# A change to a kernel

A Trainium2 kernel in raw Bass. Each change is traced through the code before it is run; then its result is given, and at the end why.

## The inputs

From the reference program:

~~~python
kernel_name = 'mk_decoder_preln_d4_seqx_r4_ed7d3e'
~~~

The reference program's inputs, by name, type and shape:

~~~text
x: float32 [16, 128, 256]
ctx_1024: float32 [16, 128, 256]
mask_BxS2_bf1: bool [16, 128]
L0_attn_Wq: float32 [768, 256]
L0_attn_bq: float32 [768]
L0_attn_gq: float32 [16]
L0_attn_bq_ln: float32 [16]
L0_attn_keys: float32 [32, 64, 16]
L0_attn_values: float32 [32, 64, 32]
L0_attn_Wres: float32 [32, 16]
L0_attn_bres: float32 [32]
L0_attn_Wmem: float32 [64, 32]
L0_attn_bmem: float32 [64]
L0_attn_Wo: float32 [256, 1024]
L0_attn_g_out: float32 [256]
L0_attn_b_out: float32 [256]
L0_xattn_Wk: float32 [256, 256]
L0_xattn_Wv: float32 [256, 256]
L0_xattn_bv: float32 [256]
L0_xattn_Wq: float32 [256, 256]
L0_xattn_bq: float32 [256]
L0_xattn_Wo: float32 [256, 256]
L0_xattn_bo: float32 [256]
L0_ffn_router_weight: float32 [32, 256]
L0_ffn_router_bias: float32 [32]
L0_ffn_gate_w: float32 [32, 128, 256]
L0_ffn_up_w: float32 [32, 128, 256]
L0_ffn_down_w: float32 [32, 256, 128]
L0_ffn_shared_gate_w: float32 [256, 256]
L0_ffn_shared_up_w: float32 [256, 256]
L0_ffn_shared_down_w: float32 [256, 256]
L1_attn_W_in: float32 [256, 1024]
L1_attn_conv_w: float32 [512, 1, 4]
L1_attn_conv_b: float32 [512]
L1_attn_W_xproj: float32 [512, 33]
L1_attn_W_dt: float32 [1, 512]
L1_attn_b_dt: float32 [512]
L1_attn_A_log: float32 [512, 16]
L1_attn_D: float32 [512]
L1_attn_W_out: float32 [512, 256]
L1_attn_norm_w: float32 [256]
L1_xattn_gm: float32 [256]
L1_xattn_bm: float32 [256]
L1_xattn_gl: float32 [256]
L1_xattn_bl: float32 [256]
L1_xattn_Wq: float32 [256, 1024]
L1_xattn_Wk: float32 [256, 1024]
L1_xattn_Wv: float32 [256, 1024]
L1_xattn_Wo: float32 [1024, 256]
L1_ffn_kernel: bfloat16 [256, 256]
L1_ffn_input_scale: float32 [1]
L1_ffn_kernel_scale: float32 [1]
L1_ffn_bias: bfloat16 [256]
L2_attn_Wq: float32 [256, 256]
L2_attn_Wk: float32 [256, 256]
L2_attn_Wv: float32 [256, 256]
L2_xattn_Wq: float32 [256, 256]
L2_xattn_bq: float32 [256]
L2_xattn_Wk: float32 [256, 256]
L2_xattn_bk: float32 [256]
L2_xattn_Wv: float32 [256, 256]
L2_xattn_bv: float32 [256]
L2_xattn_Wo: float32 [256, 256]
L2_xattn_bo: float32 [256]
L2_ffn_gate_W: float32 [256, 8]
L2_ffn_gate_b: float32 [8]
L2_ffn_W1: float32 [8, 256, 1024]
L2_ffn_b1: float32 [8, 1024]
L2_ffn_W2: float32 [8, 1024, 256]
L2_ffn_b2: float32 [8, 256]
L3_attn_w_in: float32 [256, 256]
L3_attn_b_in: float32 [256]
L3_attn_conv_w: float32 [256, 256, 3]
L3_attn_conv_b: float32 [256]
L3_attn_A_log: float32 [256, 16]
L3_attn_D: float32 [256]
L3_attn_w_B: float32 [16, 256]
L3_attn_b_B: float32 [16]
L3_attn_w_C: float32 [16, 256]
L3_attn_b_C: float32 [16]
L3_attn_w_d1: float32 [16, 256]
L3_attn_b_d1: float32 [16]
L3_attn_w_d2: float32 [256, 16]
L3_attn_b_d2: float32 [256]
L3_attn_w_out: float32 [256, 256]
L3_attn_b_out: float32 [256]
L3_xattn_Wq: float32 [256, 256]
L3_xattn_bq: float32 [256]
L3_xattn_Wkv: float32 [256, 512]
L3_xattn_bkv: float32 [512]
L3_xattn_Wproj: float32 [256, 256]
L3_xattn_bproj: float32 [256]
L3_ffn_wi: float32 [1024, 256]
L3_ffn_bi: float32 [1024]
L3_ffn_wo: float32 [256, 1024]
L3_ffn_bo: float32 [256]
L3_ffn_lora_A: float32 [8, 16, 256]
L3_ffn_lora_B: float32 [8, 1024, 16]
L3_ffn_gate_w: float32 [8, 256]
L3_ffn_gate_b: float32 [8]
~~~

## The kernel

This version passes the check below. Parts that the changes do not touch are left out, as marked.

~~~python
from contextlib import ExitStack
import numpy as np
import concourse.bass as bass
from concourse import mybir
F32 = mybir.dt.float32
BF16 = mybir.dt.bfloat16
FP8 = mybir.dt.float8e4
U32 = mybir.dt.uint32
U8 = mybir.dt.uint8
ALU = mybir.AluOpType
ACT = mybir.ActivationFunctionType
AX = mybir.AxisListType
P = 128
# ... lines 14 to 18 left out
GT = GROUP * P
BANK = 512
# ... lines 21 to 23 left out
class Signal:
    def __init__(self, totals, sem, num, per):
        self.totals, self.sem, self.num, self.per, self.base = totals, sem, num, per, totals.get(num, 0)
    def up(self, by=1):
        self.totals[self.num] = self.totals.get(self.num, 0) + by
        return self.sem, by
    def at(self, turn, part=None):
        return self.sem, self.base + turn * self.per + (self.per if part is None else part + 1)
class Fills:
    def __init__(self, s, name, banks, by):
        self.banks, self.by = banks, by
        self.full = s.flag(name + "_full")
        self.gone = {e: s.flag(f"{name}_emptied_{e}") for e in sorted(set(by))}
    def bank(self, n):
        return self.banks[n % len(self.banks)]
    def filled(self, n):
        return self.full.at(n)
    def done(self, n):
        return self.gone[self.by[n % len(self.by)]].up()
    def emptied(self, n):
        e = self.by[n % len(self.by)]
        rounds, left = divmod(n, len(self.by))
        return self.gone[e].at(rounds * self.by.count(e) + self.by[:left + 1].count(e) - 1)
    def before(self, n):
        return [self.emptied(n - len(self.banks))] if n >= len(self.banks) else []
class Planned(Fills):
    def __init__(self, s, name, banks, plan):
        super().__init__(s, name, banks, [e for _, e in plan])
        self.number = {what: n for n, (what, _) in enumerate(plan)}
    def __getitem__(self, what):
        return self.number[what]
class Core:
    def __init__(self, nc, ctx, W):
        self.nc, self.ctx, self.W = nc, ctx, W
        self.twins = [ctx.enter_context(nc.psum_tensor(f"bank{n}", [P, 2, BANK], F32)) for n in range(4)]
        self.banks = [twin[:, n, :] for twin in self.twins for n in range(2)]
# ... lines 60 to 71 left out
        at = self.low
# ... lines 73 to 84 left out
        self.tiles, self.loads = {}, 0
# ... lines 86 to 88 left out
        at = self.c.low if self.side == "low" else self.c.high - self.size
# ... lines 90 to 108 left out
class Stage:
    def __init__(self, c, name, low=0, high=0):
        self.c, self.name = c, name
        self.at, self.end = c.low + low, c.high - high
        self.sems = []
    def sb(self, name, shape, dt=F32):
        at = self.at
# ... lines 116 to 118 left out
    def flag(self, name, per=1):
# ... lines 120 to 122 left out
        return Signal(self.c.totals, sem, num, per)
# ... lines 124 to 139 left out
        self.sums, self.moments = s.flag(name + "_sums"), s.flag(name + "_moments")
# ... lines 141 to 180 left out
def one_head(c, s, w, name, cross):
# ... lines 182 to 186 left out
    qT, kT = [s.sb(f"qT{n}", [P, KC, GT]) for n in range(2)], [s.sb(f"kT{n}", [P, KC, GT]) for n in range(2)]
    v = [s.sb(f"v{n}", [P, GROUP, D]) for n in range(2)]
    prob, pT, oT = s.sb("prob", [P, GROUP, P]), s.sb("pT", [P, GROUP, P]), s.sb("oT", [P, KC, GT])
# ... lines 190 to 192 left out
    front = Fills(s, "front", c.banks[0:4], "av")
# ... lines 194 to 198 left out
    flat = lambda t: t[:, :, :].rearrange("p b k -> p (b k)")
    row = lambda n: X[:, n, :]
# ... lines 201 to 299 left out
    def scalar(what, g):
# ... lines 301 to 311 left out
        elif what in ("qk0", "qk1"):
# ... lines 313 to 315 left out
            if cross:
                act.activation(qT[g % 2][:, m, :], front.bank(n)[:, :], ACT.Identity, bias=bqs[:, m:m + 1], scale=D ** -0.5).then_inc(*front.done(n))
            else:
                act.activation(qT[g % 2][:, m, :], front.bank(n)[:, :], ACT.Copy, scale=D ** -0.5).then_inc(*front.done(n))
# ... lines 320 to 332 left out
        elif what == "flip" and not cross:
# ... lines 334 to 337 left out
            act.copy(flat(pT), late.bank(n)[:, :]).then_inc(*late.done(n))
# ... lines 339 to 342 left out
    def vector(what, g):
# ... lines 344 to 386 left out
        elif what == "flip" and cross:
# ... lines 388 to 391 left out
            dve.tensor_copy(flat(pT), late.bank(n)[:, :]).then_inc(*late.done(n))
# ... lines 393 to 436 left out
def many_heads(c, s, w, name, heads=16, hd=16):
# ... lines 438 to 444 left out
    one = s.sb("one", [P, 2, 2 * hd])
    prob = [[s.sb(f"prob{n}{j}", [P, 4, P]) for j in range(4)] for n in range(2)]
    pT = [[s.sb(f"pT{n}{j}", [P, 4, P]) for j in range(4)] for n in range(2)]
# ... lines 448 to 452 left out
    row = lambda n: X[:, n, :]
# ... lines 454 to 481 left out
    score = [Fills(s, f"score{j}", [c.banks[j]], "a") for j in range(4)]
    flip = Fills(s, "flip", c.banks[4:6], "av")
    mix = Fills(s, "mix", c.banks[6:7], "v")
    def tensor(what, n):
# ... lines 486 to 523 left out
        elif what == "score":
# ... lines 525 to 529 left out
            for j in range(4):
                for gone in score[j].before(n):
                    pe.wait_ge(*gone)
            for m in range(KC):
                for parity in range(2):
                    for j in range(4):
                        at, strip = 2 * m + parity, slice(32 * j, 32 * j + 32)
                        t = pe.matmul(score[j].bank(n)[:, at * P:(at + 1) * P], q[g % 2][parity][strip, m, cols], kT[g % 2][strip, m, cols],
                                      start=True, stop=True)
                        if at == 3:
                            t.then_inc(*score[j].full.up())
        elif what == "flip":
# ... lines 542 to 544 left out
            pe.wait_ge(*score[j].emptied(u))
# ... lines 546 to 548 left out
        elif what == "mix":
# ... lines 550 to 552 left out
            if b == 0:
                pe.wait_ge(*side.emptied(side["value", 2 * g]))
                pe.wait_ge(*side.emptied(side["value", 2 * g + 1]))
# ... lines 556 to 559 left out
            for m in range(KC):
                for total in range(2):
                    cols = slice((2 * total + m) * P, (2 * total + m + 1) * P)
                    for parity in range(2):
                        for j in range(4):
                            weight = one[:, parity, :] if total else v[g % 2][:, b, 8 * m + 2 * j + parity, :]
                            t = pe.matmul(mix.bank(n)[32 * j:32 * j + 32, cols], weight, pT[n % 2][j][:, 2 * m + parity, :],
# ... lines 567 to 576 left out
    def empty_turn(engine, copy, n):
        g, k = divmod(n, 4)
        at = side["turn", n]
        if g:
            engine.wait_ge(*side.filled(side["value", 2 * g - 1]))
        engine.wait_ge(*side.filled(at))
        copy((xT if k < KC else cT)[:, k % KC, :], side.bank(at)[:, :]).then_inc(*side.done(at))
    def empty_value(engine, copy, n):
        g, half = divmod(n, 2)
        at = side["value", n]
        engine.wait_ge(*side.filled(at))
        made = side.bank(at)[:, :].rearrange("p (b h r e) -> p b h r e", b=2, r=2, e=hd)
        to = v[g % 2][:, 2 * half:2 * half + 2, :, :].rearrange("p b (h r) e -> p b h r e", r=2)
        for b in range(2):
            for parity in range(2):
                t = copy(to[:, b, :, parity, parity * hd:parity * hd + hd], made[:, b, :, parity, :])
        t.then_inc(*side.done(at))
    def empty_flip(engine, copy, n):
# ... lines 595 to 598 left out
        copy(pT[u % 2][j][:, :, :].rearrange("p i k -> p (i k)"), flip.bank(n)[:, :]).then_inc(*flip.done(n))
    def scalar(what, n):
# ... lines 601 to 604 left out
        elif what == "q":
# ... lines 606 to 608 left out
            for parity in range(2):
                t = act.activation(q[g % 2][parity][:, m, :], side.bank(at)[:, :], ACT.Identity, bias=bq[:, parity, m:m + 1], scale=mask[:, parity:parity + 1])
            t.then_inc(*side.done(at))
        elif what == "value" and n % 2 == 0:
            empty_value(act, act.copy, n)
        elif what == "soft":
            for j in range(4):
# ... lines 616 to 618 left out
                for i in range(4):
                    t = act.activation(prob[n % 2][j][:, i, :], score[j].bank(n)[:, i * P:(i + 1) * P], ACT.Exp, bias=top[:, j, i:i + 1])
                t.then_inc(*score[j].done(n))
        elif what == "flip" and n % 2 == 0:
            empty_flip(act, act.copy, n)
    def vector(what, n):
        if what == "begin":
# ... lines 626 to 632 left out
            for parity in range(2):
                dve.memset(one[:, parity, parity * hd:(parity + 1) * hd], 1.0)
            t = dve.tensor_scalar(mask[:, :], mask[:, :], hd ** -0.5, None, ALU.mult)
# ... lines 636 to 655 left out
        elif what == "value" and n % 2:
            empty_value(dve, dve.tensor_copy, n)
        elif what == "soft":
            for j in range(4):
                dve.wait_ge(*score[j].filled(n))
                dve.tensor_reduce(top[:, j, :], score[j].bank(n)[:, :].rearrange("p (i k) -> p i k", i=4), AX.X, ALU.max, negate=True).then_inc(*topped.up())
# ... lines 662 to 690 left out
def perceiver(c, s, w, name, heads=16, hd=64):
    nc, X = c.nc, c.X
    pe, act, dve, pool = nc.tensor, nc.scalar, nc.vector, nc.gpsimd
    HB, UNITS = 8, 4 * NSEQ
# ... lines 695 to 700 left out
    qT, kT = [s.sb(f"qT{n}", [P, HB, P]) for n in range(2)], [s.sb(f"kT{n}", [P, HB, 2 * P]) for n in range(2)]
    v = [s.sb(f"v{n}", [P, 2, heads * hd]) for n in range(2)]
    masked, prob = [s.sb(f"masked{n}", [P, 4, 2 * P]) for n in range(2)], [s.sb(f"prob{n}", [P, 4, 2 * P]) for n in range(3)]
    low, total, inv = s.sb("low", [P, 2, 4]), s.sb("total", [P, 3, 4]), s.sb("inv", [P, 3, 4])
    pT = [s.sb(f"pT{n}", [P, 2, 2, P]) for n in range(4)]
# ... lines 706 to 710 left out
    row = lambda n: X[:, n, :]
    def order():
# ... lines 713 to 721 left out
        for i in range(UNITS + 4):
# ... lines 723 to 730 left out
            if i < UNITS:
                yield "score", i
# ... lines 733 to 748 left out
    side = Planned(s, "side", c.banks[7:8], [(step, emptier[step[0]][step[1] % len(emptier[step[0]])]) for step in order() if step[0] in emptier])
    score = [Fills(s, f"score{j}", c.banks[2 * j:2 * j + 2], "v") for j in range(2)]
    flip = Fills(s, "flip", c.banks[4:6], "av")
    def tensor(what, n):
# ... lines 753 to 791 left out
        elif what == "v":
            a, part = divmod(n, 4)
            half, cols = part // 2, slice(part % 2 * BANK, (part % 2 + 1) * BANK)
# ... lines 795 to 800 left out
        elif what == "score":
# ... lines 802 to 805 left out
            for j in range(2):
                for gone in score[j].before(n):
                    pe.wait_ge(*gone)
            for i in range(2):
                m = 2 * part + i
                for j in range(2):
                    strip = slice(j * hd, (j + 1) * hd)
                    t = pe.matmul(score[j].bank(n)[:, i * 2 * P:(i + 1) * 2 * P], qT[a % 2][strip, m, :], kT[a % 2][strip, m, :], start=True, stop=True)
                    if i == 1:
                        t.then_inc(*score[j].full.up())
# ... lines 816 to 824 left out
        elif what == "mix":
# ... lines 826 to 833 left out
            for i in range(2):
                m, cols = 2 * part + i, slice((2 * (part % 2) + i) * P, (2 * (part % 2) + i + 1) * P)
                for half in range(2):
                    for j in range(2):
                        h = 2 * m + j
                        t = pe.matmul(c.banks[6][j * hd:(j + 1) * hd, cols], v[a % 2][:, half, h * hd:(h + 1) * hd], pT[(2 * n + i) % 4][:, half, j, :],
# ... lines 840 to 851 left out
        at = side["k", n]
# ... lines 853 to 856 left out
        at = side["v", n]
# ... lines 858 to 861 left out
    def empty_flip(engine, copy, n):
# ... lines 863 to 865 left out
        copy(pT[n % 4][:, :, :, :].rearrange("p a j k -> p (a j k)"), flip.bank(n)[:, :]).then_inc(*flip.done(n))
    def scalar(what, n):
        if what == "begin":
            act.wait_ge(*w.ready)
        elif what == "turn":
            at = side[what, n]
            act.wait_ge(*side.filled(at))
            for k in range(KC):
                for part in range(2):
                    t = act.activation(kvT[n % 2][:, k, part * P:(part + 1) * P], side.bank(at)[:, (2 * k + part) * P:(2 * k + part + 1) * P], ACT.Identity,
                                       bias=w["affine"][:, 2 * part + 1, k:k + 1], scale=w["affine"][:, 2 * part, k:k + 1])
            t.then_inc(*side.done(at))
        elif what == "q":
# ... lines 879 to 881 left out
            act.activation(qT[a % 2][:, 4 * half:4 * half + 4, :].rearrange("p m t -> p (m t)"), side.bank(at)[:, :], ACT.Copy,
                           scale=-hd ** -0.5).then_inc(*side.done(at))
# ... lines 884 to 887 left out
        elif what == "soft":
            for j in range(2):
                if n >= 3 and j == 0:
                    act.wait_ge(*flip.filled(2 * (n - 3) + 1))
                act.wait_ge(*score[j].emptied(n))
                for i in range(2):
                    h = 2 * i + j
                    t = act.activation(prob[n % 3][:, h, :], masked[n % 2][:, h, :], ACT.Exp, bias=low[:, n % 2, h:h + 1], scale=-1.0,
# ... lines 896 to 899 left out
        elif what == "mix" and n % 2:
# ... lines 901 to 904 left out
            act.copy(oT[a % 2][:, 4 * pair:4 * pair + 4, :].rearrange("p m t -> p (m t)"), c.banks[6][:, :]).then_inc(*unmixed.up())
    def vector(what, n):
        if what == "begin":
            dve.wait_ge(*w.ready)
            flat = hide[:, :, :].rearrange("p b k -> p (b k)")
            dve.tensor_copy(flat, w["keep"][:, :]).then_inc(*hid.up())
# ... lines 911 to 913 left out
            dve.tensor_scalar(flat, flat, 0.0, 1e30, ALU.is_equal, ALU.mult).then_inc(*begun.up())
# ... lines 915 to 938 left out
        elif what == "soft":
            if n % 4 == 0:
                dve.wait_ge(*side.emptied(side["hide", n // 4]))
            for j in range(2):
                if n >= 2 and j == 0:
                    dve.wait_ge(*softened.at(n - 2))
                dve.wait_ge(*score[j].filled(n))
                for i in range(2):
                    h = 2 * i + j
                    t = dve.tensor_tensor_reduce(masked[n % 2][:, h, :], score[j].bank(n)[:, i * 2 * P:(i + 1) * 2 * P], hidden[n // 4 % 2][:, :], 1.0, 3e38,
                                                 ALU.add, ALU.min, low[:, n % 2, h:h + 1])
                t.then_inc(*score[j].done(n))
# ... lines 951 to 977 left out
class Scan:
    def __init__(self, c, s, w, name, units, banks, ybanks, drive):
# ... lines 980 to 984 left out
        self.spread = Fills(s, "spread", banks, "va")
# ... lines 986 to 1036 left out
    def scalar(self, what, N, dt, A, ready):
        act, n = self.c.nc.scalar, N % 16
        if what == "spread":
# ... lines 1040 to 1043 left out
            for m in range(2):
                t = act.activation(self.decay[N % 2][:, m, :], dt[:, m, :], ACT.Exp, scale=A[:, m, n:n + 1])
# ... lines 1046 to 1050 left out
    def vector(self, what, N, dtx, ready):
# ... lines 1052 to 1060 left out
        elif what == "scan":
            flat = lambda t: t[:, :, :].rearrange("p m t -> p (m t)")
# ... lines 1063 to 1066 left out
            dve.tensor_tensor_scan(flat(self.state[N % 3]), flat(self.decay[N % 2]), flat(self.drive), 0.0, ALU.mult, ALU.add).then_inc(*self.scanned.up())
# ... lines 1068 to 1079 left out
def mamba(c, s, w, name, taps=4):
# ... lines 1081 to 1091 left out
    scan = Scan(c, s, w, name, 2 * NGROUP, c.banks[4:6], c.banks[0:2], c.twins[1])
# ... lines 1093 to 1097 left out
    row = lambda n: X[:, n, :]
# ... lines 1099 to 1117 left out
    side = Planned(s, "side", c.banks[6:8], [(step, emptier[step[0]]) for step in order() if step[0] in emptier])
# ... lines 1119 to 1165 left out
    def scalar(what, n):
# ... lines 1167 to 1170 left out
        elif what == "apply":
            act.wait_ge(*norm.normed.at(n))
            for b in range(GROUP):
                t = act.activation(row(GROUP * n + b), row(GROUP * n + b), ACT.Identity, bias=back[:, b:b + 1], scale=grow[:, b:b + 1])
            t.then_inc(*moved.up())
        elif what == "turn":
# ... lines 1177 to 1181 left out
            act.activation(xT[:, k, :], side.bank(at)[:, :], ACT.Copy, scale=w["norm_w"][:, k:k + 1]).then_inc(*side.done(at))
# ... lines 1183 to 1196 left out
        elif what == "silu":
            act.wait_ge(*convolved.at(4 * n + 3))
            act.wait_ge(*side.emptied(side["gate", 4 * n + 3]))
            flat = lambda t: t[:, :, :].rearrange("p m t -> p (m t)")
            act.activation(flat(xc[n % 2]), flat(xc[n % 2]), ACT.Silu).then_inc(*silued.up())
            act.activation(flat(z[n % 2]), flat(z[n % 2]), ACT.Silu).then_inc(*shaped.up())
            act.preload_act_table_set(EXP_AND_LN)
        elif what == "delta":
            at = side[what, n]
            act.wait_ge(*side.filled(at))
            for half in range(2):
                if n >= 2 and half == 0:
                    act.wait_ge(*scan.scanned.at(16 * (2 * (n - 2) + 1) + 15))
                for m in range(2 * half, 2 * half + 2):
                    scale, bias = w["w_dt"][:, m:m + 1], w["cols"][:, m, taps + 1:taps + 2]
                    act.activation(dt[n % 2][:, m, :], side.bank(at)[:, :], ACT.Relu, bias=bias, scale=scale)
                    t = act.activation(soft[:, m, :], side.bank(at)[:, :], ACT.Abs, bias=bias, scale=scale)
                t.then_inc(*softened.up()) if half == 0 else t.then_inc(*side.done(at))
        elif what == "step":
            g, half = divmod(n, 2)
            flat = halves(soft, half).rearrange("p m t -> p (m t)")
            act.wait_ge(*side.emptied(side["delta", g]))
            act.activation(flat, flat, ACT.Exp, scale=-1.0).then_inc(*stepped.up())
            act.wait_ge(*stepped.at(n))
            act.activation(flat, flat, ACT.Ln, bias=1.0).then_inc(*placed.up())
# ... lines 1222 to 1325 left out
def sequence_ssm(c, s, w, name, taps=3, rank=16):
# ... lines 1327 to 1339 left out
    scan = Scan(c, s, w, name, NGROUP, c.banks[4:6], c.banks[0:2], c.twins[1])
# ... lines 1341 to 1344 left out
    sums, moments, cshift, croot, cback = s.flag("csums"), s.flag("cmoments"), s.flag("cshift"), s.flag("croot"), s.flag("cback")
    finished, shaped = s.flag("finished"), s.flag("shaped")
    row = lambda n: X[:, n, :]
    by_sequence = lambda t: t.rearrange("p (b t) -> p b t", b=GROUP)
    flat = lambda t: t[:, :, :].rearrange("p m t -> p (m t)")
# ... lines 1350 to 1365 left out
    side = Planned(s, "side", c.banks[6:8], [(step, emptier[step[0]]) for step in order() if step[0] in emptier])
# ... lines 1367 to 1427 left out
    def scalar(what, n):
# ... lines 1429 to 1432 left out
        elif what == "apply":
            act.wait_ge(*norm.normed.at(n))
            for b in range(GROUP):
                t = act.activation(row(GROUP * n + b), row(GROUP * n + b), ACT.Identity, bias=back[:, b:b + 1], scale=grow[:, b:b + 1])
# ... lines 1437 to 1444 left out
        elif what == "silu":
            if n >= 2:
                act.wait_ge(*side.filled(side["out", 2 * (n - 2) + 1]))
            for m in range(KC):
                at = side["conv", 2 * n + m]
                act.wait_ge(*cback.at(2 * n + m))
                for b in range(GROUP):
                    cut = slice(b * P, (b + 1) * P)
                    t = act.activation(h[n % 2][:, m, cut], side.bank(at)[:, cut], ACT.Silu, bias=cmr[m][:, b:b + 1], scale=crs[m][:, b:b + 1])
# ... lines 1454 to 1459 left out
        elif what == "delta":
# ... lines 1461 to 1465 left out
            act.activation(dt[g % 2][:, m, :], side.bank(at)[:, :], ACT.Relu, bias=w["cols"][:, m, 2:3])
            act.activation(soft[:, m, :], side.bank(at)[:, :], ACT.Abs, bias=w["cols"][:, m, 2:3]).then_inc(*side.done(at))
        elif what == "step":
            act.wait_ge(*side.emptied(side["delta", 2 * n + 1]))
            act.activation(flat(soft), flat(soft), ACT.Exp, scale=-1.0).then_inc(*stepped.up())
            act.wait_ge(*stepped.at(n))
            act.activation(flat(soft), flat(soft), ACT.Ln, bias=1.0).then_inc(*placed.up())
# ... lines 1473 to 1628 left out
def lora(c, s, w, name, experts=8, ff=1024, rank=16):
# ... lines 1630 to 1642 left out
    row = lambda n: X[:, n, :]
# ... lines 1644 to 1667 left out
    side = Planned(s, "side", c.banks[4:6], [(step, emptier[step[0]][step[1] % len(emptier[step[0]])]) for step in order() if step[0] in emptier])
    base, change = Fills(s, "base", c.banks[0:2], "a"), Fills(s, "change", c.banks[2:4], "v")
    out = Fills(s, "out", c.banks[6:8], "v")
    def tensor(what, n):
# ... lines 1672 to 1697 left out
        elif what == "up":
            g, m = divmod(n, FC)
            cols = slice(m * P, (m + 1) * P)
# ... lines 1701 to 1721 left out
        at = side["turn", n]
# ... lines 1723 to 1726 left out
    def scalar(what, n):
# ... lines 1728 to 1734 left out
        elif what == "up":
# ... lines 1736 to 1742 left out
            act.activation(h1[:, m, :], base.bank(n)[:, :], ACT.Relu, bias=w["bi"][:, m:m + 1]).then_inc(*base.done(n))
# ... lines 1744 to 1844 left out
def fp8_linear(c, s, w, name):
# ... lines 1846 to 1859 left out
    turn, out = Fills(s, "turn", c.banks[0:4], "a"), Fills(s, "out", c.banks[4:8], "a")
    row = lambda n: X[:, n, :]
# ... lines 1862 to 1905 left out
    def scalar(what, n):
        if what == "begin":
            act.wait_ge(*begun.at(1))
        elif what == "quantize":
            size, scale, value = quantized_from(n)
# ... lines 1911 to 1914 left out
            act.activation(pick[:, 0:size], value, ACT.Abs, scale=scale).then_inc(*sized.up())
# ... lines 1916 to 1927 left out
        elif what == "out":
# ... lines 1929 to 1932 left out
            act.activation(yb[g % 2][:, b, :], out.bank(n)[:, 0:D], ACT.Copy, scale=prod[:, 0:1]).then_inc(*out.done(n))
    def vector(what, n):
# ... lines 1935 to 1947 left out
        elif what == "quantize":
            size, scale, value = quantized_from(n)
# ... lines 1950 to 1955 left out
            dve.tensor_scalar(small8[n % 2][:, 0:size], value, scale, None, ALU.mult, saturate=False).then_inc(*cast.up())
            dve.tensor_scalar(big8[:, 0:size], value, scale, 0.5, ALU.mult, ALU.mult, saturate=False).then_inc(*spilled.up())
# ... lines 1958 to 1980 left out
class Lists:
    def __init__(self, c, s, w, side, hot, one, experts, picks, tiles):
        self.c, self.w, self.side, self.hot, self.one = c, w, side, hot, one
        self.experts, self.picks, self.tiles = experts, picks, tiles
        E, cols = experts, NSEQ * picks
        self.held, self.full = s.sb("held", [P, NSEQ + 1, E]), s.sb("full", [P, E, NSEQ])
        self.counts, self.first, self.row0 = s.sb("counts", [P, E]), s.sb("first", [P, E + 1]), s.sb("row0", [P, E])
        self.slot, self.at, self.pos, self.tile = s.sb("slot", [P, NSEQ, E]), s.sb("at", [P, cols]), s.sb("pos", [P, cols]), s.sb("tile", [P, cols])
        self.marks, self.lane, self.token = s.sb("marks", [P, tiles]), s.sb("lane", [P, 1]), s.sb("token", [P, NSEQ])
        self.spot, self.mine = [s.sb(f"spot{n}", [P, P]) for n in range(4)], [s.sb(f"mine{n}", [P, picks, tiles]) for n in range(4)]
# ... lines 1991 to 1994 left out
    def order(self):
# ... lines 1996 to 1998 left out
        for b in range(NSEQ):
            yield "mine", b
# ... lines 2001 to 2020 left out
    def tensor(self, what, n):
# ... lines 2022 to 2036 left out
        elif what == "list":
# ... lines 2038 to 2042 left out
            for j in range(self.picks):
# ... lines 2044 to 2046 left out
                t = pe.matmul(side.bank(at)[:, 0:self.tiles], self.spot[col % 4][:, :], self.mine[n % 4][:, j, :], start=col == 0, stop=last)
                t.then_inc(*(side.full if last else self.listing).up())
    def vector(self, what, n):
# ... lines 2050 to 2088 left out
        elif what == "mine":
# ... lines 2090 to 2092 left out
            dve.tensor_tensor(self.mine[n % 4][:, :, :], self.marks[:, :].unsqueeze(1).broadcast_to(wide),
# ... lines 2094 to 2108 left out
def memory_attention(c, s, w, name, slots=48, kdim=16, nkeys=64, hd=64, chunks=6, per=8, pairs=4):
    nc, X = c.nc, c.X
    pe, act, dve, pool = nc.tensor, nc.scalar, nc.vector, nc.gpsimd
    UNITS, RING = chunks * NSEQ, 6
    norm, last = Norm(c, s, "norm", rows=1), Norm(c, s, "last", rows=1)
    kn, kbd, vw = s.sb("kn", [P, 16]), s.sb("kbd", [P, pairs, pairs * P]), s.sb("vw", [P, 16, P])
    wr, wr1, brow = s.sb("wr", [P, per, hd]), s.sb("wr1", [P, hd]), s.sb("brow", [P, 2, hd])
    mean, bmean, eights, least = s.sb("mean", [P, KC, slots]), s.sb("bmean", [P, slots]), s.sb("eights", [P, hd]), s.sb("least", [P, 1])
    xh, xT = [s.sb(f"xh{n}", [P, D]) for n in range(3)], s.sb("xT", [P, KC, P])
    q, sq, qv = s.sb("q", [P, slots, kdim]), s.sb("sq", [P, slots, kdim]), s.sb("qv", [P, slots])
    qT = [s.sb(f"qT{n}", [P, chunks, P]) for n in range(2)]
    t = [s.sb(f"t{n}", [P, 2, per, nkeys]) for n in range(RING)]
    top, low = [s.sb(f"top{n}", [P, per, 8]) for n in range(2)], [s.sb(f"low{n}", [P, per, 8]) for n in range(2)]
    tot, base = [s.sb(f"tot{n}", [P, per]) for n in range(2)], [s.sb(f"base{n}", [P, per]) for n in range(2)]
    pT, neg = [s.sb(f"pT{n}", [P, pairs, P]) for n in range(2)], [s.sb(f"neg{n}", [P, BANK]) for n in range(2)]
    fk, fq = [s.sb(f"fk{n}", [P, 8, P]) for n in range(2)], [s.sb(f"fq{n}", [P, 8, P]) for n in range(2)]
    fv, sm = [s.sb(f"fv{n}", [P, 2 * per, hd]) for n in range(2)], [[s.sb(f"sm{j}{n}", [P, 4, P]) for n in range(2)] for j in range(2)]
# ... lines 2126 to 2129 left out
    negated, kept, inverted = (s.flag(k) for k in ("negated", "kept", "inverted"))
    centred, stored = s.flag("centred"), s.flag("stored", 3)
    row = lambda n: X[:, n, :]
    flat = lambda a: a.rearrange("p s k -> p (s k)")
    feature = lambda n: (n // chunks) * 4 + (0, 1, None, None, 2, 3)[n % chunks]
    value = lambda n: n % chunks in (2, 3)
    def order():
        def front(a):
            return [("norm", a), ("stats", a + 1), ("xturn", a), ("query", 2 * a), ("query", 2 * a + 1), ("square", a), ("scale", a), ("qturn", 2 * a), ("qturn", 2 * a + 1)]
# ... lines 2139 to 2145 left out
        yield "res", 0
# ... lines 2147 to 2150 left out
        yield "score", 0
        for n in range(UNITS + 4):
            if n % chunks == 0 and n // chunks + 1 < NSEQ:
                ahead = front(n // chunks + 1)
            if n + 1 < UNITS:
# ... lines 2156 to 2158 left out
                yield "score", n + 1
# ... lines 2160 to 2169 left out
            if ahead:
                yield ahead.pop(0)
            if n < UNITS:
                yield "spare", n
            if behind:
                yield behind.pop(0)
            if 0 <= n - 4 < UNITS:
                yield "recall", n - 4
                if (n - 4) % chunks == chunks - 1:
                    yield from behind
                    behind = attend((n - 4) // chunks)
            if ahead:
                yield ahead.pop(0)
            if n < UNITS:
                yield "total", n
# ... lines 2185 to 2192 stand in the diff
                     "pair": [(("pair", 2 * n + j), "v") for j in range(2)], "mix": [(("num", n), "v"), (("den", n), "a")], "out": [(("out", n), "v")]}.get(what, [])
    side = Planned(s, "side", c.banks[6:8], attended)
    def tensor(what, n):
        if (what, n) in front.number:
            at = front[what, n]
            for gone in front.before(at):
                pe.wait_ge(*gone)
        if (what, n) in side.number and what != "pair":
            to = side[what, n]
            for gone in side.before(to):
                pe.wait_ge(*gone)
        if what == "begin":
            pe.wait_ge(*w.ready)
        elif what == "keys":
            pe.wait_ge(*keyed.at(0))
            for j in range(pairs):
                m = pe.transpose(side.bank(to)[:, j * P:(j + 1) * P], w["keys"][:, n * pairs + j, :], c.ident[:, :])
            m.then_inc(*side.full.up())
        elif what == "vals":
            for j in range(pairs):
                m = pe.matmul(side.bank(to)[:, j * P:(j + 1) * P], w["vals"][:, n * pairs + j, :], w["wmem2"][:, :], start=True, stop=True)
            m.then_inc(*side.full.up())
        elif what in ("res", "bres"):
            pe.matmul(side.bank(to)[:, 0:hd], w["wres" if what == "res" else "bres"][:, :], w["wmem"][:, :], start=True, stop=True).then_inc(*side.full.up())
        elif what == "xturn":
# ... lines 2218 to 2221 left out
        elif what == "query":
# ... lines 2223 to 2226 left out
            pe.wait_ge(*front.emptied(front["xturn", a]))
            for k in range(KC):
                m = pe.matmul(front.bank(at)[:, 0:hi - lo], xT[:, k, :], w["wq"][:, k, lo:hi], start=k == 0, stop=k == KC - 1)
            m.then_inc(*front.full.up())
        elif what == "qturn":
            a, half = divmod(n, 2)
            pe.wait_ge(*scaled.at(a))
            for i, ch in enumerate(range(4) if half == 0 else (4, 5)):
                m = pe.transpose(front.bank(at)[:, i * P:(i + 1) * P], flat(q[:, :, :])[:, ch * P:(ch + 1) * P], c.ident[:, :])
            m.then_inc(*front.full.up())
        elif what == "score":
            a, ch = divmod(n, chunks)
            if n == 0:
                pe.wait_ge(*side.emptied(side["keys", 3]))
# ... lines 2241 to 2247 stand in the diff
            pe.wait_ge(*picked.at(n))
            for j in range(pairs):
                m = pe.transpose(turn.bank(n)[:, j * P:(j + 1) * P], flat(t[n % RING][:, 0, :, :])[:, j * P:(j + 1) * P], c.ident[:, :])
            m.then_inc(*turn.full.up())
        elif what == "recall":
            a, ch = divmod(n, chunks)
            if n == 0:
                pe.wait_ge(*side.emptied(side["vals", 3]))
# ... lines 2256 to 2269 stand in the diff
            pe.wait_ge(*kept.at(4 * a + 3))
            for j in range(2):
                for gone in side.before(side["pair", 2 * n + j]):
                    pe.wait_ge(*gone)
            for i in range(4):
                for j in range(2):
                    rows = slice(hd * j, hd * j + hd)
                    m = pe.matmul(side.bank(side["pair", 2 * n + j])[:, i * P:(i + 1) * P], fk[a % 2][rows, 4 * half + i, :], fq[a % 2][rows, 4 * half + i, :],
                                  start=True, stop=True)
                    if i == 3:
                        m.then_inc(*side.full.up())
        elif what == "mix":
            a, half = divmod(n, 2)
            pe.wait_ge(*recall.emptied(chunks * a + 3))
            if n == 0:
                pe.wait_ge(*begun.at(0, 6))
            for part in ("num", "den"):
# ... lines 2287 to 2291 left out
                for i in range(4):
                    for j in range(2):
                        weight = fv[a % 2][:, 8 * half + 2 * i + j, :] if part == "num" else eights[:, :]
                        m = pe.matmul(side.bank(to)[hd * j:hd * j + hd, i * P:(i + 1) * P], weight, sm[j][half][:, i, :], start=True, stop=True)
# ... lines 2296 to 2302 left out
    def scalar(what, n):
# ... lines 2304 to 2308 left out
        elif what == "keys":
            to = side["keys", n]
            act.wait_ge(*side.filled(to))
            act.copy(kbd[:, n, :], side.bank(to)[:, :]).then_inc(*side.done(to))
        elif what == "xturn":
            at = front[what, n]
            if n:
                act.wait_ge(*front.filled(front["query", 2 * n - 1]))
            act.wait_ge(*front.filled(at))
            act.copy(xT[:, :, :].rearrange("p k t -> p (k t)"), front.bank(at)[:, 0:D]).then_inc(*front.done(at))
        elif what == "square":
            act.wait_ge(*front.emptied(front["query", 2 * n + 1]))
            act.activation(flat(sq[:, :, :]), flat(q[:, :, :]), ACT.Square).then_inc(*squared.up())
        elif what == "scale":
            act.wait_ge(*summed.at(n))
            act.activation(qv[:, :], qv[:, :], ACT.Ln).then_inc(*rooted.up())
            act.wait_ge(*rooted.at(n, 0))
            act.activation(qv[:, :], qv[:, :], ACT.Exp, scale=-0.5).then_inc(*rooted.up())
        elif what == "qturn":
            a, half = divmod(n, 2)
            at = front[what, n]
            lo, hi = (0, 4) if half == 0 else (4, 6)
            if a >= 2:
                act.wait_ge(*recall.filled(chunks * (a - 2) + hi - 1))
            act.wait_ge(*front.filled(at))
            act.activation(qT[a % 2][:, lo:hi, :].rearrange("p c t -> p (c t)"), front.bank(at)[:, 0:(hi - lo) * P], ACT.Identity, bias=w["gb"][:, 1:2],
                           scale=w["gb"][:, 0:1]).then_inc(*front.done(at))
        elif what == "score":
            if n >= RING:
                act.wait_ge(*turn.filled(n - RING))
# ... lines 2339 to 2345 stand in the diff
            act.activation(both, both, ACT.Exp).then_inc(*exped.up())
        elif what == "top":
            act.wait_ge(*lowered.at(n))
            act.activation(flat(low[n % 2][:, :, :]), flat(low[n % 2][:, :, :]), ACT.Exp).then_inc(*raised.up())
        elif what == "total":
            act.wait_ge(*totalled.at(n))
            act.activation(tot[n % 2][:, :], tot[n % 2][:, :], ACT.Ln).then_inc(*logged.up())
        elif what == "turn":
            if n >= 2:
                act.wait_ge(*recall.filled(n - 2))
            act.wait_ge(*turn.filled(n))
            act.copy(pT[n % 2][:, :, :].rearrange("p j t -> p (j t)"), turn.bank(n)[:, :]).then_inc(*turn.done(n))
        elif what == "recall":
            a, ch = divmod(n, chunks)
            if value(n):
# ... lines 2361 to 2377 stand in the diff
            to = side["den", n]
            if n >= 2:
                act.wait_ge(*side.emptied(side["num", n - 2]))
            elif n == 0:
                act.wait_ge(*begun.at(0, 6))
            act.wait_ge(*side.filled(to))
            act.activation(den[n % 2][:, :], side.bank(to)[:, :], ACT.Ln, bias=least[:, 0:1]).then_inc(*side.done(to))
            act.wait_ge(*side.emptied(to))
            act.activation(den[n % 2][:, :], den[n % 2][:, :], ACT.Exp, scale=-1.0).then_inc(*inverted.up())
    def vector(what, n):
        if what == "begin":
            dve.wait_ge(*w.ready)
            for k in range(KC):
                m = dve.tensor_reduce(mean[:, k, :], w["wq"][:, k, :].rearrange("p (s e) -> p s e", e=kdim), AX.X, ALU.add)
# ... lines 2392 to 2411 left out
            dve.memset(eights[:, :], hd ** 0.5)
            dve.memset(least[:, :], hd ** 0.5 * 1e-5).then_inc(*begun.up())
# ... lines 2414 to 2416 left out
        elif what == "res":
            to = side["res", 0]
            dve.wait_ge(*side.filled(to))
            dve.tensor_copy(wr1[:, :], side.bank(to)[:, 0:hd]).then_inc(*side.done(to))
            dve.wait_ge(*side.emptied(to))
            dve.tensor_tensor(wr[:, :, :], wr1[:, :].unsqueeze(1).broadcast_to([P, per, hd]), w["own"][:, :].unsqueeze(2).broadcast_to([P, per, hd]), ALU.mult).then_inc(*centred.up())
        elif what == "bres":
# ... lines 2424 to 2426 left out
            for j in range(2):
                rows = slice(hd * j, hd * j + hd)
                m = dve.tensor_tensor(brow[rows, j, :], side.bank(to)[rows, 0:hd], w["bmem_row"][rows, :], ALU.add)
            m.then_inc(*side.done(to))
            dve.wait_ge(*side.emptied(to))
        elif what == "vals":
# ... lines 2433 to 2436 left out
            dve.tensor_tensor(vw[:, pairs * n:pairs * n + pairs, :], side.bank(to)[:, :].rearrange("p (j d) -> p j d", j=pairs),
                              brow[:, :, :].rearrange("p j d -> p (j d)").unsqueeze(1).broadcast_to([P, pairs, P]), ALU.add).then_inc(*side.done(to))
# ... lines 2439 to 2444 left out
        elif what == "query":
# ... lines 2446 to 2448 left out
            if n and half == 0:
                dve.wait_ge(*front.filled(front["qturn", 2 * a - 1]))
            dve.wait_ge(*front.filled(at))
            dve.tensor_tensor(flat(q[:, lo:hi, :]), front.bank(at)[:, 0:(hi - lo) * kdim], w["bq"][:, lo * kdim:hi * kdim], ALU.add).then_inc(*front.done(at))
# ... lines 2453 to 2459 left out
        elif what == "scale":
            dve.wait_ge(*rooted.at(n))
            dve.tensor_tensor(q[:, :, :], q[:, :, :], qv[:, :].unsqueeze(2).broadcast_to([P, slots, kdim]), ALU.mult).then_inc(*scaled.up())
        elif what == "top":
# ... lines 2464 to 2467 left out
            dve.wait_ge(*score.emptied(n))
            for i in range(per):
# ... lines 2470 to 2474 left out
            dve.tensor_tensor(low[n % 2][:, :, :], top[n % 2][:, :, :], top[n % 2][:, :, 0:1].broadcast_to([P, per, 8]), ALU.subtract).then_inc(*lowered.up())
# ... lines 2476 to 2480 left out
        elif what == "spare":
            dve.wait_ge(*topped.at(n))
            for i in range(per):
# ... lines 2484 to 2516 left out
    def gpsimd(what, n):
# ... lines 2518 to 2522 left out
        elif what == "base":
# ... lines 2524 to 2526 left out
            pool.tensor_tensor(both, both, base[n % 2][:, :].unsqueeze(1).unsqueeze(3).broadcast_to([P, 2, per, nkeys]), ALU.subtract).then_inc(*shifted.up())
        elif what == "exp":
            pool.wait_ge(*exped.at(n))
            mine = flat(t[n % RING][:, 0, :, :])
            pool.tensor_tensor(mine, mine, flat(t[n % RING][:, 1, :, :]), ALU.subtract).then_inc(*picked.up())
        elif what == "recall" and not value(n):
            a, ch = divmod(n, chunks)
            f = feature(n)
            to = (fk if ch < 2 else fq)[a % 2][:, ch % 4 * pairs:ch % 4 * pairs + pairs, :].rearrange("p j t -> p (j t)")
            pool.wait_ge(*recall.emptied(n))
            pool.wait_ge(*positive.at(f))
            pool.tensor_tensor(to, to, neg[f % 2][:, :], ALU.add).then_inc(*kept.up())
# ... lines 2539 to 2552 left out
def top1(c, s, w, name, experts=8, ff=1024, tiles=24):
    nc, X, W = c.nc, c.X, c.W
    pe, act, dve, pool, sp = nc.tensor, nc.scalar, nc.vector, nc.gpsimd, nc.sync
    FC, RING, E = ff // P, 8, experts
# ... lines 2557 to 2562 left out
    hot, one, hotT = s.sb("hot", [P, NSEQ, E]), s.sb("one", [P, NSEQ, 1, E]), s.sb("hotT", [E, GT])
# ... lines 2564 to 2571 left out
    row = lambda n: X[:, n, :]
# ... lines 2573 to 2614 left out
        order_of_fills += [("up", 2 * n - 2), ("up", 2 * n - 1)] if 1 <= n <= tiles else []
        order_of_fills += [("turn_h", 2 * n - 4), ("turn_h", 2 * n - 3)] if 2 <= n <= tiles + 1 else []
        order_of_fills += [("down", n - 3)] if 3 <= n else []
    side = Planned(s, "side", c.banks, list(fills()))
    lists = Lists(c, s, w, side, hot, one, E, 1, tiles)
    def tensor(what, n):
# ... lines 2621 to 2644 left out
        elif what == "owe":
            g, half = divmod(n, 2)
            pe.wait_ge(*side.emptied(side["flip", g]))
            for b in range(2):
                cols = slice((2 * half + b) * P, (2 * half + b + 1) * P)
# ... lines 2650 to 2720 left out
    def vector(what, n):
        at = side.number.get((what, n))
# ... lines 2723 to 2772 left out
        elif what in ("slots", "owner", "mine", "spot", "tokens"):
# ... lines 2774 to 2848 left out
def top4(c, s, w, name, experts=32, groups=4, picks=4, tiles=96):
    nc, X = c.nc, c.X
    pe, act, dve, pool, sp = nc.tensor, nc.scalar, nc.vector, nc.gpsimd, nc.sync
    E, RING, PAIRS, per = experts, 8, tiles // 2, experts // groups
# ... lines 2853 to 2861 left out
    hot, one = s.sb("hot", [P, NSEQ, E]), s.sb("one", [P, NSEQ, picks, E])
# ... lines 2863 to 2869 left out
    row = lambda n: X[:, n, :]
# ... lines 2871 to 2908 left out
    plan = []
    for g in range(NGROUP):
        plan += [(("turn", 2 * g), "a"), (("turn", 2 * g + 1), "v"), (("gate", g), "a")]
        for j in (2 * g, 2 * g + 1):
            plan += [(("shared_gate", j), "a"), (("shared_up", j), "v")]
        plan += [(("shared_down", 2 * g), "v"), (("shared_down", 2 * g + 1), "v")]
    plan += [(("total", 0), "v"), (("rank", 0), "v"), (("owner", 0), "v"), (("list", 0), "v")]
    for n in range(PAIRS + 3):
        plan += [(("turn_x", n), "v")] if n < PAIRS else []
        plan += [(("up", n - 1), "v")] if 1 <= n <= PAIRS else []
        plan += [(("turn_h", n - 2), "a")] if 2 <= n <= PAIRS + 1 else []
        plan += [(("down", n - 3), "av"[n % 2])] if 3 <= n else []
    side = Planned(s, "side", c.banks, plan)
    lists = Lists(c, s, w, side, hot, one, E, picks, tiles)
    def tensor(what, n):
# ... lines 2924 to 2950 left out
        elif what == "shared_down":
# ... lines 2952 to 2954 left out
            for b in range(2):
                cols = slice((2 * half + b) * P, (2 * half + b + 1) * P)
# ... lines 2957 to 2992 left out
        at = side["turn", n]
# ... lines 2994 to 2998 left out
        at = side["down", n]
# ... lines 3000 to 3004 left out
        at = side.number.get((what, n))
# ... lines 3006 to 3031 left out
    def choose(g):
        lane, mine = w["iota"][:, 0:groups].unsqueeze(1).broadcast_to(wide), slice(GROUP * g, GROUP * g + GROUP)
# ... lines 3034 to 3036 left out
        for b in range(GROUP):
            for n in range(groups):
                t = dve.max(top[:, b, n, :], sfc[:, b, n * per:(n + 1) * per])
# ... lines 3040 to 3059 left out
        dve.tensor_tensor(view, view, gsel[:, :, :].unsqueeze(3).broadcast_to([P, GROUP, groups, per]), ALU.mult).then_inc(*routed.up())
# ... lines 3061 to 3071 left out
        dve.tensor_tensor(one[:, mine, :, :], w["iota"][:, 0:E].unsqueeze(1).unsqueeze(1).broadcast_to(wider),
                          atf[:, :, 0:picks].unsqueeze(3).broadcast_to(wider), ALU.is_equal).then_inc(*routed.up())
        dve.wait_ge(*routed.at(g, 12))
        dve.tensor_tensor(sel[:, :, :, :], one[:, mine, :, :], sc[:, :, :].unsqueeze(2).broadcast_to(wider), ALU.mult).then_inc(*routed.up())
        dve.tensor_reduce(hot[:, mine, :], one[:, mine, :, :].rearrange("p b j e -> p b e j"), AX.X, ALU.add).then_inc(*signed.up())
# ... lines 3077 to 3088 left out
    def vector(what, n):
        at = side.number.get((what, n))
# ... lines 3091 to 3119 left out
        elif what in ("slots", "owner", "mine", "spot", "tokens"):
# ... lines 3121 to 3209 left out
        for engine in (nc.tensor, nc.vector, nc.scalar, nc.gpsimd):
# ... lines 3211 to 3358 left out
def kernel(**inputs):
# ... lines 3360 to 3363 left out
    for name, value in laid_out(inputs).items():
        arrays["in_" + name] = np.ascontiguousarray(value)
# ... lines 3366 to 3369 left out
~~~

## The check

Each version is built for the chip and then run in the instruction-level simulator with its race detector on. The run must end, and the outputs must be finite and agree with the reference within bounds. A version can fail by a data race, a semaphore race, a deadlock, NaN or inf, wrong values, a read of memory that it has not written, or a refusal by the build. The simulator fills memory that was never written with NaN and refuses most reads of bytes that still belong to an earlier tile.

## Change 1, to the kernel above

~~~diff
--- before.py
+++ after.py
@@ -2185,8 +2185,9 @@
         yield from behind
     def plan(of):
         return [((what, n), of[what][n % len(of[what])]) for what, n in order() if what in of]
-    front = Planned(s, "front", c.banks[5:6], plan({"xturn": "a", "query": "v", "qturn": "a"}))
-    score, turn, recall = Fills(s, "score", c.banks[0:2], "a"), Fills(s, "turn", c.banks[2:3], "a"), Fills(s, "recall", c.banks[3:5], "a")
+    front = Planned(s, "front", c.banks[3:4], plan({"xturn": "a", "query": "v", "qturn": "a"}))
+    by_bank = lambda a: a.rearrange("p (j x) -> p j x", j=2)
+    score, turn, recall = Fills(s, "score", [c.twins[0][:, :, 0:2 * P]], "a"), Fills(s, "turn", c.banks[2:3], "a"), Fills(s, "recall", [c.twins[2][:, :, 0:2 * P]], "a")
     attended = []
     for what, n in order():
         attended += {"keys": [(("keys", n), "a")], "vals": [(("vals", n), "v")], "res": [(("res", n), "v")], "bres": [(("bres", n), "v")],
@@ -2241,7 +2242,10 @@
             for gone in score.before(n):
                 pe.wait_ge(*gone)
             pe.wait_ge(*front.emptied(front["qturn", 2 * a + ch // 4]))
-            pe.matmul(score.bank(n)[:, :], qT[a % 2][:, ch, :], kbd[:, ch % pairs, :], start=True, stop=True).then_inc(*score.full.up())
+            for j in range(2):
+                strip = slice(hd * j, hd * j + hd)
+                m = pe.matmul(score.bank(n)[:, j, :], qT[a % 2][strip, ch, :], kbd[strip, ch % pairs, j * 2 * P:(j + 1) * 2 * P], start=True, stop=True)
+            m.then_inc(*score.full.up())
         elif what == "turn":
             for gone in turn.before(n):
                 pe.wait_ge(*gone)
@@ -2256,14 +2260,20 @@
             for gone in recall.before(n):
                 pe.wait_ge(*gone)
             pe.wait_ge(*turn.emptied(n))
-            for j in range(pairs):
-                out, res, known = recall.bank(n)[:, j * P:(j + 1) * P], wr[:, 2 * j:2 * j + 2, :].rearrange("p s d -> p (s d)"), vw[:, ch % pairs * pairs + j, :]
-                if value(n):
-                    pe.matmul(out, qT[a % 2][:, ch, :], res, start=True, stop=False)
-                    m = pe.matmul(out, pT[n % 2][:, j, :], known, start=False, stop=True)
-                else:
-                    pe.matmul(out, res, qT[a % 2][:, ch, :], start=True, stop=False)
-                    m = pe.matmul(out, known, pT[n % 2][:, j, :], start=False, stop=True)
+            for i in range(2):
+                for j in (i, i + 2):
+                    strip = slice(32 * j, 32 * j + 32)
+                    out, res, mine = recall.bank(n)[:, j // 2, i * P:(i + 1) * P], wr[strip, 2 * j:2 * j + 2, :].rearrange("p s d -> p (s d)"), qT[a % 2][strip, ch, :]
+                    if value(n):
+                        pe.matmul(out, mine, res, start=True, stop=False)
+                    else:
+                        pe.matmul(out, res, mine, start=True, stop=False)
+                for j in (i, i + 2):
+                    out, known = recall.bank(n)[:, j // 2, i * P:(i + 1) * P], vw[:, ch % pairs * pairs + j, :]
+                    if value(n):
+                        m = pe.matmul(out, pT[n % 2][:, j, :], known, start=False, stop=True)
+                    else:
+                        m = pe.matmul(out, known, pT[n % 2][:, j, :], start=False, stop=True)
             m.then_inc(*recall.full.up())
         elif what == "pair":
             a, half = divmod(n, 2)
@@ -2339,7 +2349,7 @@
             elif n < 2:
                 act.wait_ge(*keyed.at(0))
             act.wait_ge(*score.filled(n))
-            act.copy(flat(t[n % RING][:, 0, :, :]), score.bank(n)[:, :]).then_inc(*score.done(n))
+            act.copy(by_bank(flat(t[n % RING][:, 0, :, :])), score.bank(n)[:, :, :]).then_inc(*score.done(n))
         elif what == "exp":
             both = t[n % RING][:, :, :, :].rearrange("p a s k -> p (a s k)")
             act.wait_ge(*shifted.at(n))
@@ -2361,17 +2371,17 @@
                 if ch == 2 and a >= 2:
                     act.wait_ge(*side.filled(side["num", 2 * (a - 2) + 1]))
                 act.wait_ge(*recall.filled(n))
-                act.copy(flat(fv[a % 2][:, per * (ch - 2):per * (ch - 1), :]), recall.bank(n)[:, :]).then_inc(*recall.done(n))
+                act.copy(by_bank(flat(fv[a % 2][:, per * (ch - 2):per * (ch - 1), :])), recall.bank(n)[:, :, :]).then_inc(*recall.done(n))
             else:
                 f = feature(n)
                 to = (fk if ch < 2 else fq)[a % 2][:, ch % 4 * pairs:ch % 4 * pairs + pairs, :].rearrange("p j t -> p (j t)")
                 if f >= 2:
                     act.wait_ge(*kept.at(f - 2))
                 act.wait_ge(*recall.filled(n))
-                act.activation(neg[f % 2][:, :], recall.bank(n)[:, :], ACT.Relu, scale=-1.0).then_inc(*negated.up())
+                act.activation(by_bank(neg[f % 2][:, :]), recall.bank(n)[:, :, :], ACT.Relu, scale=-1.0).then_inc(*negated.up())
                 if ch == 0 and a >= 2:
                     act.wait_ge(*side.filled(side["pair", 4 * (a - 2) + 3]))
-                act.activation(to, recall.bank(n)[:, :], ACT.Relu).then_inc(*recall.done(n))
+                act.activation(by_bank(to), recall.bank(n)[:, :, :], ACT.Relu).then_inc(*recall.done(n))
                 act.wait_ge(*negated.at(f))
                 act.activation(neg[f % 2][:, :], neg[f % 2][:, :], ACT.Exp, scale=-1.0).then_inc(*positive.up())
         elif what == "mix":
~~~

### Trace

1. Hunks in order.
 - Hunk 1: `front` moves from bank 5 to bank 3. `by_bank` is new and splits a width into two. `score` becomes one slot over banks 0 and 1, 256 columns each. `recall` becomes one slot over banks 4 and 5, 256 columns each. `turn` stays on bank 2.
 - Hunk 2: the score matmul of K=128, N=512 becomes two of K=64, N=256, one per bank, with one increment on the last.
 - Hunk 3: in recall, the residual matmuls shrink to 32-row strips of `wr` and `qT`; the loop order changes; the outputs spread over two banks.
 - Hunk 4: the ACT copy of the scores goes through `by_bank`.
 - Hunk 5: the three ACT reads of recall go through `by_bank`.

2. Bank map of the stage. `c.banks` lists twin 0 as banks 0 and 1, twin 1 as 2 and 3, twin 2 as 4 and 5, twin 3 as 6 and 7. The new owners are score 0-1, turn 2, front 3, recall 4-5, side 6-7. Does anything overlap? Bank 5 left `front` in the same hunk that gave it to recall, and bank 3 left recall in that hunk. No bank has two owners.

3. Shapes and names. `c.twins[0][:, :, 0:2 * P]` is [128, 2, 256], so `score.bank(n)[:, j, :]` is [128, 256], 1 KiB inside one bank. `by_bank(flat(t[...][:, 0, :, :]))` takes [128, 512] to [128, 2, 256]. `neg` is [P, BANK], giving the same. `to` is four blocks of 128, also 512. `fv[:, 8*(ch-2):8*(ch-1), :]` is 8*64 = 512. All pairs match. `by_bank` is defined before the engine functions run. `mine` in tensor is a local set in each pass before its use.

4. Is one ACT instruction over two banks legal? The partition comes from dim 0. The second dim steps 512 fp32, one bank, inside the same partition of a [P, 2, BANK] tensor, so the read stays inside the tensor. The advanced-details page of the Trainium skill says a single instruction may read several PSUM banks. The destinations are fp32 in SBUF. Legal.

5. Score values. For j=0 the strip is rows 0-63 and the columns of kbd are 0-255; for j=1, rows 64-127 and columns 256-511. A chunk holds 8 slots of 16 dims, so rows 0-63 are slots 0-3, and columns 0-255 are the 64 keys of slots 0-3. Could the dropped half hold nonzero terms? The fill of `w["keys"]` is left out, but the old full contraction put all 8 slots against each column and still had to give per-slot scores, which `t` as [2, per, nkeys] then treats slot by slot. The name `kbd` and the width `pairs * P` fit block-diagonal data. The off-block rows are taken as zero, and the result is unchanged but for rounding.

6. Score on the array. The two matmuls occupy row tiles 0-63 and 64-127 and may run together. The PSUM page warns against two row tiles writing one bank at once; here j=0 goes to bank 0 and j=1 to bank 1. Each has `start=True, stop=True`, so no open group is cleared. The increment sits only on j=1; matmuls complete in program order by the TensorE page, so `score.full` covers j=0 too. Strips at 0 and 64 match between lhsT and rhs.

7. Score slots by count. `before(0)` is empty. `before(1)` is `emptied(0)`, threshold base+1. `before(6)` is `emptied(5)`, base+6. The last, n=UNITS-1, waits for `emptied(UNITS-2)`. Can the tighter wait make a cycle? The order yields score n in an earlier step than score n+1. The ACT step of score n waits on `score.filled(n)` and, for n >= 6, `turn.filled(n - RING)`, an earlier step. These all point backwards in the printed order, so no cycle appears. The elided parts of the order cannot be traced, but score n+1 stays after score n.

8. Recall columns. i=0 takes j=0 (bank 4, columns 0-127) and j=2 (bank 5, columns 0-127). i=1 takes j=1 (bank 4, columns 128-255) and j=3 (bank 5, columns 128-255). Read back through `by_bank`, positions 0-127, 128-255, 256-383, 384-511 are j = 0, 1, 2, 3, the old layout.

9. Recall residual. `wr` is `wr1` times `own`, with own broadcast over hd. For j the columns are slots 2j and 2j+1, whose dims occupy rows 32j to 32j+31. j=3 uses rows 96-127 with slots 6 and 7. Is `own` zero elsewhere? Its fill is not printed, but a [P, per] factor beside a [P, hd] matrix serves as the slot mask, and the old full sum needs it. The operands have shapes [32, 128] and [32, 128], both starting at 32j, a permitted position. The output uses all 128 partitions in both the value and feature forms.

10. Accumulation bits. Sequence for one n: res j=0 start into bank 4; res j=2 start into bank 5; known j=0 adds in bank 4; known j=2 adds in bank 5; then res j=1 start clears bank 4's bits; res j=3 clears bank 5's; known j=1 and j=3 add. Does a clear hit an open group? When res j=1 starts, the j=0 group has already had its stop matmul, and data are not cleared. Only one group is open per bank at any moment. The pairing (i, i+2) rather than (0, 1) is what makes this hold.

11. Row tiles in one bank. Res j=0 (rows 0-31) and res j=1 (rows 32-63) both write bank 4. Between them stand the known matmuls, which contract all 128 partitions and use every row group, so the two strips are not adjacent. Res j=0 and known j=0 share row group 0, and program order covers them. The concurrent pair, j=0 with j=2, uses banks 4 and 5; j=1 with j=3 does likewise. The preceding unit's matmuls are fenced by `recall.before(n)`.

12. Recall waits. `before(1)` is `emptied(0)`; `before(4)` is `emptied(3)`; the last waits on UNITS-2. ACT at step n-1 waits on `kept.at(f - 2)`, `side.filled(... a - 2 ...)` and `negated.at(f)`, all earlier work or its own. For features two ACT reads precede reuse; the second carries `recall.done`, and ACT is a strict FIFO, so the Relu into `neg`, issued before it, is covered; `negated` is also awaited before Exp. There is no backward dependency on recall n.

13. Reuse of qT. `qturn` waits on `recall.filled(chunks * (a - 2) + hi - 1)`, still incremented by the final known matmul, after all four strips. Score still waits on `front.emptied(front["qturn", ...])`. `wr` is first read at the same step as before; `side.emptied(side["vals", 3])` still stands at n=0. The elided start of the stage is unchanged; any hand-over of bank 3 from an earlier stage lies in lines left out.

14. Neighbours. `pair` also uses two row tiles but into side banks 6-7, disjoint from score and recall. The DVE read of `front` in bank 3 meets no PE write except through `front.before`.

15. Weighing. No fault follows from the printed lines. The riskiest new access is the 32-row `start=True` write into a bank shared by two strips; the loop `for j in (i, i + 2)` with `recall.bank(n)[:, j // 2, ...]` and the full-height known matmuls between strips closes it. The remaining doubt is the elided weight layout and the stage boundary. The forecast is that the version passes.

Verdict before the run: it passes the check (chance of passing: 88 in 100).

### Result

The version failed with a data race.

~~~text
PsumBankConflict: PSUM bank conflict (core 0): PE WRITE(bank2) and the earlier PE WRITE(bank2) both use PSUM bank 4, partitions 0-31, and nothing orders them: the earlier instruction is PE instruction #79 and engine PE is only synchronized with PE instructions through #70. PSUM collision: two Tensor Engine matmuls from different row tiles (stationary operands at SBUF partitions 0 and 32, tiling mode 32x128) write the same PSUM bank quadrant (partitions 0-127 and 0-127) without ordering. The PE array runs different row tiles of one tiling mode concurrently; on trn2 this is NRT error 1004 (PSUM_COLLISION) at 4 or more fp32 columns per matmul and silently wrong sums at 1-2 columns.
Prior Instruction I-384 :  PE Matmult wait:S[L0_attn_turn_emptied_a]>=1 out=[dt.float32@bank2_set:[[1024, 128], [1, 128]]] in=[dt.float32@L0_attn_qT0_221_set:[[768, 32], [1, 128]], dt.float32@L0_attn_wr_207_set:[[512, 32], [1, 128]]] start_tensor_calc=True stop_tensor_calc=False tile_size=(32, 128) tile_position=(0, 0) 
Current Instruction I-388 :  PE Matmult out=[dt.float32@bank2_set+128:[[1024, 128], [1, 128]]] in=[dt.float32@L0_attn_qT0_221_set+24576:[[768, 32], [1, 128]], dt.float32@L0_attn_wr_207_set+16512:[[512, 32], [1, 128]]] start_tensor_calc=True stop_tensor_calc=False tile_size=(32, 128) tile_position=(32, 0) 
~~~

## Trying a fix

Both writers named are residual matmuls of the first recall: I-384 is j=0, stationary `qT` at partition 0, and I-388 is j=1, at partition 32 and column 128. `strip = slice(32 * j, 32 * j + 32)` gives each j its own 32-row tile, while `j // 2` sends j=0 and j=1 to bank 4 and j=2 and j=3 to bank 5. I-386 and I-387, the full-height matmuls between them, supply no wait; PE is synchronized only through #70. Step 11 took them for an order. The repair can give every bank a single row tile, or put a wait or an explicit drain between tiles. Rows `hd * (j // 2)` onward do the first: each bank keeps one 64-row tile. `score` already pairs 64-row strips with separate banks.

~~~diff
--- before.py
+++ after.py
@@ -2263,5 +2263,5 @@
             for i in range(2):
                 for j in (i, i + 2):
-                    strip = slice(32 * j, 32 * j + 32)
+                    strip = slice(hd * (j // 2), hd * (j // 2) + hd)
                     out, res, mine = recall.bank(n)[:, j // 2, i * P:(i + 1) * P], wr[strip, 2 * j:2 * j + 2, :].rearrange("p s d -> p (s d)"), qT[a % 2][strip, ch, :]
                     if value(n):
~~~

Residuals j=0 and j=1 now share tile row 0 and bank 4; j=2 and j=3 share tile row 64 and bank 5, so tiles that may run together never share a bank. The 64-row sum contains the 32-row strip, and its added rows were in the original sum too. Order, counts and space stay as they were. The risk left is another pair across a mode change or stage boundary, or a fault the first one hid. Chance of passing: 87 in 100.

The patched version passed the check.

The run confirms that one 64-row tile per bank satisfies the checker; the patched version was not run on a chip. The patch cures the fault by placement, without a new wait, and gives up the 32-row residual strips. "stationary `qT`" is false: `value(0)` is false, so `pe.matmul(out, res, mine, ...)` makes `wr` stationary and `qT` moving. Both start at the same partition, so the cause stands. That the rows of `wr` outside each 64-row strip add nothing rests on the fill of `own`, which is left out; the passing run agrees with it. No other printed place needs mending.

## Why change 1 failed

The deciding rule is in the message and on the PSUM page of the Trainium skill: writes from different row tiles into one bank need ordering by software. The checker does not count full-height matmuls in between as that ordering.

Before the change the score and recall matmuls contracted all 128 rows, so they had no row tiles; `pair` already had two, each writing its own side bank within one `pair` step. Harm on a chip is unclear: the page measures such collisions, and whether full-array matmuls in between keep the two apart is left open here.

The trace in hindsight. Step 11 went wrong. It found the exact pair, then closed it because the `known` matmuls "use every row group, so the two strips are not adjacent". That the strips are not adjacent is not a wait: the PSUM page leaves synchronization of different row tiles in one bank to software, and the printed loop has no `wait_ge` between i=0 and i=1. Program order of matmuls was taken as enough, although the packing section of the TensorE page shows tiles overlapping within it. Step 15 then named this same access as the riskiest and rested the pass on that closure.

The printed indices sufficed: `j // 2` picks the bank and `32 * j` the strip, so two strips map to each bank. In step 6 the two score strips go to separate banks, which is the form that holds, and the form that the patched version gives to recall.

To carry over. When a matmul is cut into row strips, tabulate strip start against PSUM bank and output partitions over the whole loop; writes from different strips of one tiling mode into the same quadrant of one bank need a wait or an explicit drain between them, or separate banks, or one row tile for the bank, and full-height matmuls in between do not count for this checker.
